# A change to a kernel

A Trainium2 kernel in Tile for eight cores. Each change is traced through the code before it is run; then its result is given, and at the end why.

## The inputs

From the reference program:

~~~python
kernel_name = 'mk_seq_preln_d1_jaxref_r4_37a244'
_drawn_inputs = setup_float32
def setup_float32(seed: int=0):
    np.random.seed(seed)
    _w = jnp.asarray
    def _L0_attn_setup():
        import jax, jax.numpy as jnp
        import numpy as np
        EPS = 1e-06
        def _feature_map(x):
            return jax.nn.elu(x) + 1.0
        key = jax.random.key(0)
        ks = jax.random.split(key, 4)
        B, L, C = (4, 2048, 256)
        s = 1.0 / np.sqrt(C)
        x = jax.random.normal(ks[0], (B, L, C), dtype=jnp.float32)
        Wq = jax.random.normal(ks[1], (C, C), dtype=jnp.float32) * s
        Wk = jax.random.normal(ks[2], (C, C), dtype=jnp.float32) * s
        Wv = jax.random.normal(ks[3], (C, C), dtype=jnp.float32) * s
        bq = jnp.zeros((C,), jnp.float32)
        bk = jnp.zeros((C,), jnp.float32)
        bv = jnp.zeros((C,), jnp.float32)
        return {'x': x, 'Wq': Wq, 'bq': bq, 'Wk': Wk, 'bk': bk, 'Wv': Wv, 'bv': bv}
    _L0_attn_in = _L0_attn_setup()
    def _L0_ffn_setup():
        import jax, jax.numpy as jnp
        import numpy as np
        D_MODEL = 256
        NUM_EXPERTS = 8
        HIDDEN = 1024
        TOP_K = 2
        key = jax.random.key(0)
        ks = jax.random.split(key, 6)
        x = jax.random.normal(ks[0], (2, 256, D_MODEL), dtype=jnp.float32)
        gate_w = jax.random.normal(ks[1], (NUM_EXPERTS, D_MODEL), dtype=jnp.float32) * (1.0 / np.sqrt(D_MODEL))
        w1 = jax.random.normal(ks[2], (NUM_EXPERTS, HIDDEN, D_MODEL), dtype=jnp.float32) * (1.0 / np.sqrt(D_MODEL))
        b1 = jax.random.normal(ks[3], (NUM_EXPERTS, HIDDEN), dtype=jnp.float32) * 0.01
        w2 = jax.random.normal(ks[4], (NUM_EXPERTS, D_MODEL, HIDDEN), dtype=jnp.float32) * (1.0 / np.sqrt(HIDDEN))
        b2 = jax.random.normal(ks[5], (NUM_EXPERTS, D_MODEL), dtype=jnp.float32) * 0.01
        return {'x': x, 'gate_w': gate_w, 'w1': w1, 'b1': b1, 'w2': w2, 'b2': b2}
    _L0_ffn_in = _L0_ffn_setup()
    _d = {'L0_attn_x': _L0_attn_in['x'], 'L0_attn_Wq': _L0_attn_in['Wq'], 'L0_attn_bq': _L0_attn_in['bq'], 'L0_attn_Wk': _L0_attn_in['Wk'], 'L0_attn_bk': _L0_attn_in['bk'], 'L0_attn_Wv': _L0_attn_in['Wv'], 'L0_attn_bv': _L0_attn_in['bv'], 'L0_ffn_gate_w': _L0_ffn_in['gate_w'], 'L0_ffn_w1': _L0_ffn_in['w1'], 'L0_ffn_b1': _L0_ffn_in['b1'], 'L0_ffn_w2': _L0_ffn_in['w2'], 'L0_ffn_b2': _L0_ffn_in['b2']}
    _x0 = _d['L0_attn_x']
    _d['L0_attn_x'] = jax.random.normal(jax.random.fold_in(jax.random.key(0), 1), (1, 4096, 256), dtype=_x0.dtype)
    del _x0
    return _d
def setup_float32(seed=0):
    import zlib
    import numpy as np
    out = dict(_drawn_inputs(seed))
    spreads = {'L0_attn_bq': (0.0, 0.8), 'L0_attn_bk': (0.0, 0.8), 'L0_attn_bv': (0.0, 0.1)}
    factors = {'L0_attn_Wq': 2.801, 'L0_ffn_b1': 8.0, 'L0_ffn_b2': 8.0}
    for name, (base, spread) in spreads.items():
        noise = np.random.default_rng([zlib.crc32(name.encode()), seed]).standard_normal(out[name].shape)
        drawn = base * np.exp(spread * noise) if base else spread * noise
        out[name] = jnp.asarray(drawn.astype(out[name].dtype))
    for name, factor in factors.items():
        out[name] = (out[name] * factor).astype(out[name].dtype)
    return out
def setup_inputs():
    return {k: jnp.asarray(v).astype(jnp.bfloat16) for k, v in setup_float32(0).items()}
~~~

## The kernel

This version passes the check below.

~~~python
import ml_dtypes
import numpy as np
from concourse import mybir
import concourse.bass as bass
from concourse.libnrt import PhysicalAddress, get_dma_mask_from_physical, logical_to_physical_core_id
BF = mybir.dt.bfloat16
F16 = mybir.dt.float16
F32 = mybir.dt.float32
I32 = mybir.dt.int32
U32 = mybir.dt.uint32
ACT = mybir.ActivationFunctionType
ALU = mybir.AluOpType
ET = mybir.EngineType
AX = mybir.AxisListType
G8 = [list(range(8))]
NE = 8
def input_shard_spec():
    c = ("core_a", "core_b", "hbm")
    return {
        "L0_attn_x": (None, c, None),
        "L0_ffn_w1": (c, None, None),
        "L0_ffn_w2": (c, None, None),
    }
def kernel(tc, ins, outs):
    nc = tc.nc
    x = ins["L0_attn_x"]
    out = outs[0]
    with (
        tc.sbuf_pool(name="cst", bufs=1) as cp,
        tc.sbuf_pool(name="ovl", bufs=1) as op,
        tc.psum_pool(name="gen", bufs=6) as gp,
        tc.psum_pool(name="acc", bufs=1) as qp,
    ):
        def bank(dt=F32):
            t = gp.tile([128, 512 if dt == F32 else 1024], dt, name="bank", tag="bank")
            return t
        top = [0]
        def early(name, shape, dt):
            n = 4 if dt == F32 else 2
            for d in shape[1:]:
                n *= d
            t = op.tile(shape, dt, name=name, offset=top[0])
            top[0] += (n + 31) // 32 * 32
            assert top[0] <= 32768
            return t
        RB = 65536
        RC = RB + 16384
        manual = tc.manual_schedule()
        manual.__enter__()
        xs = early("xs", [128, 4, 256], BF)
        wkv = early("wkv", [128, 2, 512], BF)
        w1s = op.tile([128, 8, 256], BF, name="w1s", offset=RB)
        wq = early("wq", [128, 2, 256], BF)
        rows = cp.tile([96, 128], BF, name="rows")
        w2s = op.tile([128, 2, 1024], BF, name="w2s", offset=RB + 4096)
        bkv = cp.tile([128, 512], BF, name="bkv")
        bqr = cp.tile([128, 256], BF, name="bqr")
        two = cp.tile([128, 128], BF, name="two")
        ones = cp.tile([128, 128], BF, name="ones")
        nc.vector.memset(ones[:], 1.0)
        nc.vector.memset(bkv[:], 0.0)
        nc.vector.memset(bkv[0:2, 0:256], 1.0)
        nc.gpsimd.memset(bqr[:], 0.0)
        nc.gpsimd.memset(bqr[0:2, :], 1.0)
        nc.vector.memset(two[:], 0.0)
        nc.vector.memset(two[0:2, :], 1.0)
        xv = x[0].rearrange("(p i) d -> p i d", p=128)
        w1v = ins["L0_ffn_w1"][0].rearrange("(n p) d -> p n d", p=128)
        for i in range(4):
            (nc.scalar if i == 3 else nc.sync).dma_start(out=xs[:, i, :], in_=xv[:, i, :])
        nc.scalar.preload_act_table_set("natural_log_exp_and_others")
        nc.scalar.dma_start(out=bkv[0:1, 0:256], in_=ins["L0_attn_bk"][:].unsqueeze(0))
        nc.scalar.dma_start(out=bkv[0:1, 256:512], in_=ins["L0_attn_bv"][:].unsqueeze(0))
        nc.sync.dma_start(out=wkv[:, :, 0:256], in_=ins["L0_attn_Wk"].rearrange("(k p) c -> p k c", p=128))
        nc.sync.dma_start(out=w1s[:, 0:1, :], in_=w1v[:, 0:1, :])
        nc.sync.dma_start(out=wkv[:, :, 256:512], in_=ins["L0_attn_Wv"].rearrange("(k p) c -> p k c", p=128))
        nc.sync.dma_start(out=wq[:], in_=ins["L0_attn_Wq"].rearrange("(k p) c -> p k c", p=128))
        nc.sync.dma_start(out=bqr[0:1, :], in_=ins["L0_attn_bq"][:].unsqueeze(0))
        nc.sync.dma_start(out=w2s[:], in_=ins["L0_ffn_w2"][0].rearrange("(m p) h -> p m h", p=128))
        nc.sync.dma_start(out=w1s[:, 1:8, :], in_=w1v[:, 1:8, :])
        nc.sync.dma_start(out=rows[80:96, :], in_=ins["L0_ffn_gate_w"].rearrange("e (j p) -> (e j) p", p=128))
        nc.sync.dma_start(out=rows[0:64, :], in_=ins["L0_ffn_b1"].rearrange("e (j p) -> (e j) p", p=128))
        nc.sync.dma_start(out=rows[64:80, :], in_=ins["L0_ffn_b2"].rearrange("e (j p) -> (e j) p", p=128))
        one = ones[:]
        eps = cp.tile([128, 1], F32, name="eps")
        nc.vector.memset(eps[:], 1e-5)
        neg1 = cp.tile([128, 1], F32, name="neg1")
        nc.vector.memset(neg1[:], -1.0)
        dif = cp.tile([128, 128], F32, name="dif")
        nc.gpsimd.iota(dif[:], [[1, 128]], base=0, channel_multiplier=-1, allow_small_or_imprecise_dtypes=True)
        ident = cp.tile([128, 128], BF, name="ident")
        nc.vector.tensor_scalar(out=ident[:], in0=dif[:], scalar1=0.0, scalar2=None, op0=ALU.is_equal)
        vaug = early("vaug", [128, 4, 8, 33], BF)
        epr = cp.tile([128, 8, 33], BF, name="epr")
        hi = float(np.asarray(1e-6 / 128, dtype=ml_dtypes.bfloat16))
        nc.gpsimd.memset(epr[:], 0.0)
        nc.gpsimd.memset(epr[0:64, :, 32:33], hi)
        nc.gpsimd.memset(epr[64:128, :, 32:33], (1e-6 - 64 * hi) / 64)
        hdif = cp.tile([128, 4], F32, name="hdif")
        nc.gpsimd.iota(hdif[:], [[-32, 4]], base=0, channel_multiplier=1, allow_small_or_imprecise_dtypes=True)
        iota8 = cp.tile([128, 8], F32, name="iota8")
        nc.gpsimd.iota(iota8[:], [[1, 8]], base=0, channel_multiplier=0, allow_small_or_imprecise_dtypes=True)
        iota1 = cp.tile([128, 512], F16, name="iota1")
        nc.gpsimd.iota(iota1[:], [[1, 512]], base=1, channel_multiplier=0, allow_small_or_imprecise_dtypes=True)
        sid = cp.tile([128, 8], F32, name="sid")
        nc.gpsimd.iota(sid[:], [[128, 8]], base=0, channel_multiplier=1, allow_small_or_imprecise_dtypes=True)
        pm = [op.tile([128, 4, 512], BF, name=f"pm{e}", offset=32768 + 4096 * e) for e in range(NE)]
        def clear(*es):
            for e in es:
                nc.gpsimd.memset(pm[e][:].rearrange("p i c -> p (i c)").bitcast(F32), 0.0)
        clear(0, 1, 2, 3)
        pmx = cp.tile([128, 4, 1536], BF, name="pmx")
        cum = cp.tile([128, 9], F32, name="cum")
        nc.gpsimd.memset(cum[:, 0:1], 0.0)
        zer = cp.tile([128, 8], F32, name="zer")
        wte = cp.tile([128, 4, 10], BF, name="wte")
        nc.gpsimd.iota(wte[:, :, 8], [[0, 4]], base=1, channel_multiplier=1, allow_small_or_imprecise_dtypes=True)
        nc.gpsimd.iota(wte[:, :, 9], [[128, 4]], base=0, channel_multiplier=0, allow_small_or_imprecise_dtypes=True)
        nc.gpsimd.memset(zer[:], 0.0)
        ypair = qp.tile([128, 2, 512], F32, name="ypair")
        ypsum = [ypair[:, m, :] for m in range(2)]
        wide = ones[:].unsqueeze(1).to_broadcast([128, 4, 128])
        for u in range(7):
            nc.tensor.matmul(ypsum[u % 2][:].rearrange("p (a c) -> p a c", a=4), lhsT=one, rhs=wide, start=True, stop=True)
        def rstd(out, tmp, var):
            nc.scalar.activation(out=tmp, in_=var, func=ACT.Ln, bias=eps[:])
            nc.scalar.activation(out=out, in_=tmp, func=ACT.Exp, scale=-0.5)
        st = cp.tile([128, 4, 6], F32, name="st")
        mv = cp.tile([128, 4, 2], F32, name="mv")
        lnv = cp.tile([128, 4], F32, name="lnv")
        rs = cp.tile([128, 4], F32, name="rs")
        xn = early("xn", [128, 4, 256], BF)
        xnt = early("xnt", [128, 2, 512], BF)
        tbs = [bank(BF) for _ in range(2)]
        kps = [bank() for _ in range(2)]
        vps = [bank() for _ in range(2)]
        sqx = cp.tile([128, 256], F32, name="sqx")
        sx = cp.tile([128, 2], F32, name="sx")
        mx2 = cp.tile([128, 1], F32, name="mx2")
        for c, f in enumerate((ACT.Copy, ACT.Square)):
            nc.scalar.activation(out=sqx[:], in_=xs[:, 3, :], func=f, accum_out=sx[:, c:c + 1])
        for i in range(2):
            nc.vector.bn_stats(out=st[:, i, :], in_=xs[:, i, :])
        for i in range(2):
            nc.vector.bn_aggr(out=mv[:, i, :], in_=st[:, i, :])
        nc.vector.scalar_tensor_tensor(out=mx2[:], in0=sx[:, 0:1], scalar=1.0 / 65536.0, in1=sx[:, 0:1], op0=ALU.mult, op1=ALU.mult)
        nc.vector.bn_stats(out=st[:, 2, :], in_=xs[:, 2, :])
        nc.vector.scalar_tensor_tensor(out=mv[:, 3, 1:2], in0=sx[:, 1:2], scalar=1.0 / 256.0, in1=mx2[:], op0=ALU.mult, op1=ALU.subtract)
        nc.vector.bn_aggr(out=mv[:, 2, :], in_=st[:, 2, :])
        nc.vector.tensor_scalar(out=mv[:, 3, 0:1], in0=sx[:, 0:1], scalar1=1.0 / 256.0, scalar2=None, op0=ALU.mult)
        pieces = [(0, 1), (1, 2), (2, 4), (4, 6), (6, 8)]
        w1o = [op.tile([128, 2, hi - lo, 128], BF, name=f"w1o{lo}", offset=RB + 8192 + 512 * lo) for lo, hi in pieces]
        w2o = op.tile([128, 2048], BF, name="w2o", offset=RB + 12288)
        rstd(rs[:, 0:2], lnv[:, 0:2], mv[:, 0:2, 1])
        def bias(ts, b, c):
            nc.tensor.matmul(ts[b][:].rearrange("p (i c) -> p i c", i=2), lhsT=two[:], rhs=bkv[:, c:c + 256].unsqueeze(1).to_broadcast([128, 2, 256]), start=True, stop=False, skip_group_check=True)
        def project(ts, b, c):
            for u in range(2):
                for k in range(2):
                    nc.tensor.matmul(ts[b][:, u * 256:(u + 1) * 256], lhsT=xnt[:, k, b * 256 + u * 128:b * 256 + (u + 1) * 128], rhs=wkv[:, k, c:c + 256], start=False, stop=(k == 1), skip_group_check=True)
        def turn_xn(b):
            for u in range(2):
                for k in range(2):
                    nc.tensor.transpose(tbs[b][:, k * 256 + u * 128:k * 256 + u * 128 + 128], xn[:, 2 * b + u, k * 128:(k + 1) * 128], ident[:])
        bias(kps, 0, 0)
        bias(kps, 1, 0)
        rstd(rs[:, 2:4], lnv[:, 2:4], mv[:, 2:4, 1])
        ex = [early(f"ex{b}", [128, 512], BF) for b in range(2)]
        kf = early("kf", [128, 4, 256], BF)
        for i in range(4):
            nc.vector.tensor_scalar(out=xn[:, i, :], in0=xs[:, i, :], scalar1=mv[:, i, 0:1], scalar2=rs[:, i:i + 1], op0=ALU.subtract, op1=ALU.mult)
        for k in range(2):
            nc.tensor.transpose(tbs[0][:, k * 128:(k + 1) * 128], xn[:, 0, k * 128:(k + 1) * 128], ident[:])
        for k in range(2):
            nc.tensor.matmul(ypsum[1][:, k * 128:(k + 1) * 128], lhsT=xn[:, 1, k * 128:(k + 1) * 128], rhs=ident[:], start=True, stop=True)
        bias(vps, 0, 256)
        for k in range(2):
            nc.tensor.matmul(ypsum[0][:, k * 128:(k + 1) * 128], lhsT=w1s[:, 0, k * 128:(k + 1) * 128], rhs=ident[:], start=True, stop=True)
        turn_xn(1)
        bias(vps, 1, 256)
        for u, src in enumerate((tbs[0], ypsum[1])):
            nc.scalar.activation(out=xnt[:, :, u * 128:(u + 1) * 128], in_=src[:, 0:256].rearrange("p (k t) -> p k t", k=2), func=ACT.Copy)
        nc.vector.tensor_copy(out=xnt[:, :, 256:512], in_=tbs[1][:, 0:512].rearrange("p (k t) -> p k t", k=2))
        nc.vector.tensor_copy(out=w1o[0][:].rearrange("p k j t -> p (k j t)"), in_=ypsum[0][:, 0:256])
        upper = cp.tile([128, 128], BF, name="upper")
        nc.vector.tensor_scalar(out=upper[:], in0=dif[:], scalar1=0.0, scalar2=None, op0=ALU.is_gt)
        nc.vector.memset(vaug[:, :, :, 32:33], 1.0)
        hge = cp.tile([128, 4], F32, name="hge")
        nc.vector.tensor_scalar(out=hge[:], in0=hdif[:], scalar1=0.0, scalar2=None, op0=ALU.is_ge)
        hmask = cp.tile([128, 4], F32, name="hmask")
        nc.vector.scalar_tensor_tensor(out=hmask[:], in0=hdif[:], scalar=32.0, in1=hge[:], op0=ALU.is_lt, op1=ALU.mult)
        kvg = early("kvg", [128, 8, 66], F32)
        w1g = [cp.tile([128, 8, 256 * (hi - lo)], BF, name=f"w1g{lo}") for lo, hi in pieces]
        w2g = [cp.tile([128, 8, 1024], BF, name=f"w2g{b}") for b in range(2)]
        coll = tc.collective(replica_groups=G8, shared_outs=[kvg[:], *[w[:] for w in w1g + w2g]], sems=8)
        cc = coll.__enter__()
        incs = {}
        def send(n, dst, src):
            incs[n] = (cc.sems[n], cc.remote_dma_broadcast_einops(dst, src, remote_sem=cc.sems[n], repeat="R p f -> S p R f"), dst)
        def recv(n):
            sem, inc, dst = incs[n]
            cc.wait_inc(sem, inc, acquire=[dst])
        send(1, w1g[0][:], w1o[0][:].rearrange("p k j t -> p (k j t)"))
        clear(4, 5)
        for ts, c in ((kps, 0), (vps, 256)):
            for b in range(2):
                project(ts, b, c)
        for b in range(2):
            nc.scalar.activation(out=ex[b][:], in_=kps[b][:], func=ACT.Exp, bias=neg1[:])
            nc.vector.scalar_tensor_tensor(out=kf[:, 2 * b:2 * b + 2, :].rearrange("p i c -> p (i c)"), in0=ex[b][:], scalar=1.0, in1=kps[b][:], op0=ALU.min, op1=ALU.max)
        for b in range(2):
            nc.scalar.activation(out=vaug[:, 2 * b:2 * b + 2, :, 0:32], in_=vps[b][:].rearrange("p (i h c) -> p i h c", i=2, h=8), func=ACT.Copy)
        qf = [early(f"qf{h}", [128, 512], BF) for h in range(2)]
        exq = [early(f"exq{hh}", [128, 512], BF) for hh in range(2)]
        qps = []
        def query(hh):
            ps = bank()
            qps.append(ps)
            nc.tensor.matmul(ps[:].rearrange("p (a c) -> p a c", a=4), lhsT=bqr[:, hh * 128:(hh + 1) * 128], rhs=wide, start=True, stop=False)
            for k in range(2):
                nc.tensor.matmul(ps[:], lhsT=wq[:, k, hh * 128:(hh + 1) * 128], rhs=xnt[:, k, :], start=False, stop=(k == 1))
            nc.scalar.activation(out=exq[hh][:], in_=ps[:], func=ACT.Exp, bias=neg1[:])
        query(0)
        kvp = ypsum[1]
        for i in range(4):
            for hh in range(2):
                nc.tensor.matmul(kvp[:, hh * 256:hh * 256 + 132], lhsT=kf[:, i, hh * 128:(hh + 1) * 128], rhs=vaug[:, i, 4 * hh:4 * hh + 4, :].rearrange("p h c -> p (h c)"), start=(i == 0 and hh == 0), stop=(i == 3), skip_group_check=True)
        query(1)
        kvc = cp.tile([128, 2, 33], F32, name="kvc")
        kvv = kvp[:].rearrange("p (h c) -> p h c", h=2)
        for b in range(4):
            nc.vector.tensor_copy(out=kvc[32 * b:32 * b + 32, :, :], in_=kvv[32 * b:32 * b + 32, :, 33 * b:33 * b + 33])
        send(0, kvg[:], kvc[:].rearrange("p h c -> p (h c)"))
        def turn_w1(q, copy):
            lo, hi = pieces[q]
            n = hi - lo
            ps = bank(BF)
            for k in range(2):
                for j in range(n):
                    c = (k * n + j) * 128
                    nc.tensor.transpose(ps[:, c:c + 128], w1s[:, lo + j, k * 128:(k + 1) * 128], ident[:])
            flat = w1o[q][:].rearrange("p k j t -> p (k j t)")
            copy(flat, ps[:, 0:256 * n])
            send(1 + q, w1g[q][:], flat)
        def act_copy(out, in_):
            nc.scalar.activation(out=out, in_=in_, func=ACT.Copy)
        def dve_copy(out, in_):
            nc.vector.tensor_copy(out=out, in_=in_)
        nc.vector.scalar_tensor_tensor(out=qf[0][:], in0=exq[0][:], scalar=1.0, in1=qps[0][:], op0=ALU.min, op1=ALU.max)
        turn_w1(1, dve_copy)
        turn_w1(2, dve_copy)
        nc.vector.scalar_tensor_tensor(out=qf[1][:], in0=exq[1][:], scalar=1.0, in1=qps[1][:], op0=ALU.min, op1=ALU.max)
        turn_w1(3, act_copy)
        turn_w1(4, act_copy)
        ps = bank(BF)
        nc.tensor.transpose(ps[:, 0:96], rows[:], ident[0:96, 0:96])
        smf = cp.tile([128, 96], F32, name="smf")
        gt = cp.tile([128, 2, 8], BF, name="gt")
        nc.vector.tensor_copy(out=gt[:], in_=ps[:, 80:96].rearrange("p (e k) -> p k e", k=2))
        nc.scalar.activation(out=smf[:], in_=ps[:, 0:96], func=ACT.Copy)
        def turn_w2(q, n):
            ps = bank(BF)
            for j in range(n):
                for m in range(2):
                    c = j * 256 + m * 128
                    nc.tensor.transpose(ps[:, c:c + 128], w2s[:, m, (2 * q + j) * 128:(2 * q + j + 1) * 128], ident[:])
            return ps[:, 0:256 * n]
        tb = bank(BF)
        for i in range(4):
            for k in range(2):
                nc.tensor.transpose(tb[:, k * 512 + i * 128:k * 512 + i * 128 + 128], xs[:, i, k * 128:(k + 1) * 128], ident[:])
        xt = early("xt", [128, 2, 512], BF)
        act_copy(xt[:].rearrange("p k t -> p (k t)"), tb[:])
        t1 = turn_w2(0, 4)
        sgp = bank()
        for k in range(2):
            nc.tensor.matmul(sgp[:, 0:8], lhsT=one, rhs=gt[:, k, :], start=(k == 0), stop=(k == 1))
        sgn = cp.tile([128, 8], F32, name="sgn")
        gc = cp.tile([128, 2, 8], F32, name="gc")
        gs = cp.tile([128, 2, 2, 8], BF, name="gs")
        nc.scalar.activation(out=sgn[:], in_=sgp[:, 0:8], func=ACT.Copy, scale=-1.0 / 256.0)
        act_copy(w2o[:, 0:1024], t1)
        nc.gpsimd.tensor_tensor(out=gc[:], in0=gt[:], in1=sgn[:].unsqueeze(1).to_broadcast([128, 2, 8]), op=ALU.add)
        nc.gpsimd.tensor_copy(out=gs[:, 0, :, :], in_=gc[:])
        nc.gpsimd.tensor_tensor(out=gs[:, 1, :, :], in0=gc[:], in1=gs[:, 0, :, :], op=ALU.subtract)
        send(6, w2g[0][:], w2o[:, 0:1024])
        aps = [bank() for _ in range(4)]
        for ps in aps:
            nc.tensor.matmul(ps[:, 0:264], lhsT=one, rhs=epr[:].rearrange("p h c -> p (h c)"), start=True, stop=False, skip_group_check=True)
        recv(0)
        gps = ypsum
        kvs = cp.tile([128, 66], F32, name="kvs")
        nc.vector.tensor_reduce(out=kvs[:], in_=kvg[:].rearrange("p r c -> p c r"), axis=AX.X, op=ALU.add)
        bd = cp.tile([128, 2, 4, 33], BF, name="bd")
        nc.vector.tensor_tensor(
            out=bd[:],
            in0=kvs[:].rearrange("p (h c) -> p h c", h=2).unsqueeze(2).to_broadcast([128, 2, 4, 33]),
            in1=hmask[:].unsqueeze(1).unsqueeze(3).to_broadcast([128, 2, 4, 33]),
            op=ALU.mult,
        )
        attn = early("attn", [128, 4, 256], BF)
        x1 = cp.tile([128, 4, 256], F32, name="x1")
        rden = cp.tile([128, 4, 8], F32, name="rden")
        at = early("at", [128, 2, 512], BF)
        st2 = cp.tile([128, 4, 6], F32, name="st2")
        mv2 = cp.tile([128, 4, 2], F32, name="mv2")
        mx = cp.tile([128, 4, 8], F32, name="mx")
        ix = cp.tile([128, 4, 8], U32, name="ix")
        def attend(i):
            for hh in range(2):
                nc.tensor.matmul(aps[i][:, hh * 132:(hh + 1) * 132], lhsT=qf[hh][:, i * 128:(i + 1) * 128], rhs=bd[:, hh, :, :].rearrange("p b c -> p (b c)"), start=False, stop=True, skip_group_check=True)
        def invert(i):
            den = aps[i][:, 0:264].rearrange("p (h c) -> p h c", c=33)[:, :, 32]
            if i < 2:
                nc.vector.reciprocal(out=rden[:, i, :], in_=den)
            else:
                nc.scalar.activation(out=rden[:, i, :], in_=den, func=ACT.Ln)
        def normal(i):
            pv = aps[i][:, 0:264].rearrange("p (h c) -> p h c", c=33)
            nc.vector.tensor_tensor(out=attn[:, i, :].rearrange("p (h c) -> p h c", c=32), in0=pv[:, :, 0:32], in1=rden[:, i, :].unsqueeze(2).to_broadcast([128, 8, 32]), op=ALU.mult)
            if i == 3:
                nc.vector.bn_stats(out=st2[:, 0, :], in_=x1[:, 0, :])
            (nc.vector if i == 3 else nc.gpsimd).tensor_tensor(out=x1[:, i, :], in0=xs[:, i, :], in1=attn[:, i, :], op=ALU.add)
        def stats2(i):
            nc.vector.bn_stats(out=st2[:, i, :], in_=x1[:, i, :])
            nc.vector.bn_aggr(out=mv2[:, i, :], in_=st2[:, i, :])
        sq = cp.tile([128, 256], F32, name="sq")
        sums = cp.tile([128, 2, 2], F32, name="sums")
        m2 = cp.tile([128, 2], F32, name="m2")
        def sums2(i):
            nc.scalar.activation(out=sq[:], in_=x1[:, i, :], func=ACT.Copy, accum_out=sums[:, 0, i - 2:i - 1])
            nc.scalar.activation(out=sq[:], in_=x1[:, i, :], func=ACT.Square, accum_out=sums[:, 1, i - 2:i - 1])
        def gate(i):
            tb = bank(BF)
            for k in range(2):
                nc.tensor.transpose(tb[:, k * 128:k * 128 + 128], attn[:, i, k * 128:(k + 1) * 128], ident[:])
            nc.scalar.activation(out=at[:, :, i * 128:(i + 1) * 128], in_=tb[:, 0:256].rearrange("p (k t) -> p k t", k=2), func=ACT.Copy)
        def gate1(i):
            for k in range(2):
                for c in range(2):
                    nc.tensor.matmul(gps[i // 2][:, (i % 2) * 8:(i % 2) * 8 + 8], lhsT=at[:, k, i * 128:(i + 1) * 128], rhs=gs[:, c, k, :], start=False, stop=(k == 1 and c == 1), skip_group_check=True)
        def top2(b):
            for u in range(2):
                nc.vector.max(out=mx[:, 2 * b + u, :], in_=gps[b][:, u * 8:(u + 1) * 8])
            for u in range(2):
                nc.vector.max_index(out=ix[:, 2 * b + u, :], in_max=mx[:, 2 * b + u, :], in_values=gps[b][:, u * 8:(u + 1) * 8])
        for i in range(4):
            attend(i)
        def gate0():
            for i in range(4):
                for k in range(2):
                    for c in range(2):
                        nc.tensor.matmul(gps[i // 2][:, (i % 2) * 8:(i % 2 + 1) * 8], lhsT=xt[:, k, i * 128:(i + 1) * 128], rhs=gs[:, c, k, :], start=(i % 2 == 0 and k == 0 and c == 0), stop=False, skip_group_check=True)
        scratch = bank()
        def fill(n):
            for _ in range(n):
                nc.tensor.matmul(scratch[:].rearrange("p (a c) -> p a c", a=4), lhsT=one, rhs=wide, start=True, stop=True)
        for i in range(4):
            invert(i)
        nc.scalar.activation(out=rden[:, 2:4, :], in_=rden[:, 2:4, :], func=ACT.Exp, scale=-1.0)
        for i in range(4):
            normal(i)
        clear(6, 7)
        nc.gpsimd.memset(pmx[:, 0:2, 0:1024].bitcast(F32), 0.0)
        gate(0)
        gate0()
        gate(1)
        gate(2)
        gate1(0)
        gate(3)
        gate1(1)
        fill(1)
        gate1(2)
        gate1(3)
        sums2(3)
        sums2(2)
        nc.vector.bn_aggr(out=mv2[:, 0, :], in_=st2[:, 0, :])
        top2(0)
        top2(1)
        sel = cp.tile([128, 4, 2, 8], BF, name="sel")
        nc.vector.tensor_tensor(out=sel[:], in0=iota8[:].unsqueeze(1).unsqueeze(1).to_broadcast([128, 4, 2, 8]), in1=ix[:, :, 0:2].unsqueeze(3).to_broadcast([128, 4, 2, 8]), op=ALU.is_equal)
        ss = cp.tile([128, 4, 8], BF, name="ss")
        nc.vector.tensor_tensor(out=ss[:], in0=sel[:, :, 0, :], in1=sel[:, :, 1, :], op=ALU.add)
        fill(4)
        rk = bank()
        nc.tensor.matmul(rk[:, 0:32], lhsT=upper[:], rhs=ss[:].rearrange("p i e -> p (i e)"), start=True, stop=False, skip_group_check=True)
        for i in range(4):
            hi = 6 if i < 2 else 5
            nc.tensor.matmul(rk[:, (i + 1) * 8:hi * 8].rearrange("p (i e) -> p i e", e=8), lhsT=one, rhs=ss[:, i:i + 1, :].to_broadcast([128, hi - 1 - i, 8]), start=False, stop=(i == 3), skip_group_check=True)
        t2 = [turn_w2(2, 2), turn_w2(3, 2)]
        scratch = bank()
        fill(5)
        stats2(1)
        dl = cp.tile([128, 4], F32, name="dl")
        lnv2 = cp.tile([128, 4], F32, name="lnv2")
        rs2 = cp.tile([128, 4], F32, name="rs2")
        rsel = cp.tile([128, 4, 8], F32, name="rsel")
        nc.vector.scalar_tensor_tensor(out=m2[:], in0=sums[:, 0, :], scalar=1.0 / 65536.0, in1=sums[:, 0, :], op0=ALU.mult, op1=ALU.mult)
        nc.vector.tensor_scalar(out=mv2[:, 2:4, 0], in0=sums[:, 0, :], scalar1=1.0 / 256.0, scalar2=None, op0=ALU.mult)
        nc.vector.scalar_tensor_tensor(out=rsel[:], in0=rk[:, 0:32].rearrange("p (i e) -> p i e", e=8), scalar=1.0, in1=ss[:], op0=ALU.add, op1=ALU.mult)
        nc.vector.scalar_tensor_tensor(out=mv2[:, 2:4, 1], in0=sums[:, 1, :], scalar=1.0 / 256.0, in1=m2[:], op0=ALU.mult, op1=ALU.subtract)
        nc.vector.tensor_tensor_scan(out=cum[:, 1:9], data0=rk[:, 32:40], data1=zer[:], initial=0.0, op0=ALU.add, op1=ALU.add)
        cnt = cp.tile([128, 24], I32, name="cnt")
        nc.vector.tensor_scalar(out=cnt[:, 0:16], in0=rk[:, 32:48], scalar1=1.0, scalar2=None, op0=ALU.max)
        nc.vector.tensor_copy(out=cnt[:, 16:24], in_=cum[:, 0:8])
        rstd(rs2[:], lnv2[:], mv2[:, :, 1])
        xn2 = [cp.tile([128, 256], BF, name=f"xn2_{i}") for i in range(4)]
        nmr = cp.tile([128, 4], F32, name="nmr")
        dls = cp.tile([128, 4], F32, name="dls")
        e21 = cp.tile([128, 4], F32, name="e21")
        def onehot0(i):
            w = 128 * (i + 1)
            nc.vector.tensor_scalar(out=pm[0][:, i, 0:w], in0=iota1[:, 0:w], scalar1=rsel[:, i, 0:1], scalar2=None, op0=ALU.is_equal)
        onehot0(0)
        onehot0(1)
        nc.vector.scalar_tensor_tensor(out=nmr[:], in0=mv2[:, :, 0], scalar=-1.0, in1=rs2[:], op0=ALU.mult, op1=ALU.mult)
        for i in range(2):
            nc.scalar.activation(out=xn2[i][:], in_=x1[:, i, :], func=ACT.Identity, bias=nmr[:, i:i + 1], scale=rs2[:, i:i + 1])
        act_copy(w2o[:, 1024:1536], t2[0])
        onehot0(2)
        onehot0(3)
        for i in (2, 3):
            nc.vector.tensor_scalar(out=xn2[i][:], in0=x1[:, i, :], scalar1=mv2[:, i, 0:1], scalar2=rs2[:, i:i + 1], op0=ALU.subtract, op1=ALU.mult)
        engs = (ET.PE, ET.Activation, ET.DVE)
        eng = {ET.PE: nc.tensor, ET.Activation: nc.scalar, ET.DVE: nc.vector}
        why = "counts are sums of 512 zeros and ones"
        sr = {}
        _, ns = nc.values_load_multi_w_load_instructions(cnt[0:1, 0:16], engines=engs, min_val=1, max_val=512, skip_runtime_bounds_check_because=why)
        for en in engs:
            for g in range(2 if en == ET.Activation else 4):
                for e in range(4 * g, 4 * g + 4):
                    sr[en, e] = eng[en].shape_register(e)
                eng[en].move_shape([sr[en, e] for e in range(4 * g, 4 * g + 4)], [[(1, ns[e])] for e in range(4 * g, 4 * g + 4)])
        _, offr = nc.values_load_multi_w_load_instructions(cnt[0:1, 16:24], engines=(ET.Activation, ET.DVE, ET.Pool), min_val=0, max_val=1024, skip_runtime_bounds_check_because=why)
        def pe(ap, e):
            return ap.shape_from_register(sr[ET.PE, e])
        def ac(ap, e):
            return ap.shape_from_register(sr[ET.Activation, e])
        def dv(ap, e):
            return ap.shape_from_register(sr[ET.DVE, e])
        for q in range(5):
            recv(1 + q)
        def onehot(e):
            for i in range(4 if e else 0):
                u = e if i > 1 else 8 + e
                nc.vector.tensor_scalar(out=dv(pm[e][:, i, :], u), in0=dv(iota1[:], u), scalar1=rsel[:, i, e:e + 1], scalar2=None, op0=ALU.is_equal)
            nc.gpsimd.tensor_copy(out=pmx[:, 0:2, bass.ds(offr[e], 256)], in_=pm[e][:, 0:2, 0:256])
            nc.gpsimd.tensor_copy(out=pmx[:, 2:4, bass.ds(offr[e], 512)], in_=pm[e][:, 2:4, :])
        xg = cp.tile([128, NE, 2, 512], BF, name="xg")
        hs = [op.tile([128, 8, 512], BF, name=f"h{e}", offset=8192 * e if e < 6 else RC + 8192 * (e - 6)) for e in range(NE)]
        def gather(e):
            for m in range(2):
                ps = ypsum[m]
                for i in (2, 3, 0, 1):
                    u = e if i > 1 else 8 + e
                    nc.tensor.matmul(pe(ps[:], u), lhsT=xn2[i][:, m * 128:(m + 1) * 128], rhs=pe(pm[e][:, i, :], u), start=(i == 2), stop=(i == 1), skip_group_check=True)
                if not e:
                    nc.scalar.activation(out=ac(xg[:, e, m, :], e), in_=ac(ps[:], e), func=ACT.Copy)
            if e:
                nc.scalar.activation(out=ac(xg[:, e, :, :], 8 + e), in_=ac(ypair[:], 8 + e), func=ACT.Copy)
        def layer1(e):
            h = hs[e]
            for j in range(8):
                if j == 4 and e == 0:
                    gather(1)
                ps = bank()
                for k in range(2):
                    q = (0, 1, 2, 2, 3, 3, 4, 4)[j]
                    lo, hi = pieces[q]
                    c = (k * (hi - lo) + j - lo) * 128
                    nc.tensor.matmul(pe(ps[:], e), lhsT=w1g[q][:, e, c:c + 128], rhs=pe(xg[:, e, k, :], e), start=(k == 0), stop=(k == 1))
                b = smf[:, e * 8 + j:e * 8 + j + 1]
                if j in ((0, 1, 3, 5, 7) if e < 6 else (0, 2, 4, 6)):
                    nc.scalar.activation(out=ac(h[:, j, :], e), in_=ac(ps[:], e), func=ACT.Relu, bias=b)
                else:
                    nc.vector.tensor_scalar(out=dv(h[:, j, :], e), in0=dv(ps[:], e), scalar1=b, scalar2=0.0, op0=ALU.add, op1=ALU.max)
        wt = cp.tile([128, 4, 2], F32, name="wt")
        dn = cp.tile([128, 4], F32, name="dn")
        wa = cp.tile([128, 2, 4, 8], F32, name="wa")
        ge = cp.tile([128, 2, 8, 8], F32, name="ge")
        own = cp.tile([128, 8, 8], F32, name="own")
        def weigh():
            nc.vector.tensor_tensor(out=dl[:], in0=mx[:, :, 1], in1=mx[:, :, 0], op=ALU.subtract)
            nc.vector.tensor_tensor(out=dls[:], in0=dl[:], in1=rs2[:], op=ALU.mult)
            nc.scalar.activation(out=e21[:], in_=dls[:], func=ACT.Exp)
            for c in range(2):
                nc.vector.tensor_tensor(out=ge[:, c, :, :], in0=sid[:].unsqueeze(2).to_broadcast([128, 8, 8]), in1=cum[:, c:c + 8].unsqueeze(1).to_broadcast([128, 8, 8]), op=ALU.is_ge)
        def weigh2():
            nc.vector.tensor_scalar(out=dn[:], in0=e21[:], scalar1=1.0, scalar2=None, op0=ALU.add)
            nc.vector.reciprocal(out=wt[:, :, 0], in_=dn[:])
            nc.vector.tensor_tensor(out=wt[:, :, 1], in0=e21[:], in1=wt[:, :, 0], op=ALU.mult)
        def weigh3():
            for c in range(2):
                nc.vector.tensor_tensor(out=wa[:, c, :, :], in0=sel[:, :, c, :], in1=wt[:, :, c:c + 1].to_broadcast([128, 4, 8]), op=ALU.mult)
            nc.vector.tensor_tensor(out=wte[:, :, 0:8], in0=wa[:, 0, :, :], in1=wa[:, 1, :, :], op=ALU.add)
            nc.vector.tensor_tensor(out=own[:], in0=ge[:, 0, :, :], in1=ge[:, 1, :, :], op=ALU.subtract)
        onehot(0)
        gather(0)
        act_copy(w2o[:, 1536:2048], t2[1])
        for g in range(2, 4):
            es = range(4 * g, 4 * g + 4)
            for e in es:
                sr[ET.Activation, e] = nc.scalar.shape_register(e)
            nc.scalar.move_shape([sr[ET.Activation, e] for e in es], [[(1, ns[e - 8]), (512, 2)] for e in es])
        send(7, w2g[1][:], w2o[:, 1024:2048])
        onehot(1)
        for e in range(NE):
            if e + 2 < NE:
                onehot(e + 2)
            layer1(e)
            if e in (1, 2, 3):
                (weigh, weigh2, weigh3)[e - 1]()
            if e + 2 < NE:
                gather(e + 2)
        recv(6)
        recv(7)
        coll.__exit__(None, None, None)
        ys = [op.tile([128, 1536], BF, name=f"ys{m}", offset=RB + 8192 + 3072 * m) for m in range(2)]
        pwt = op.tile([128, 8, 512], BF, name="pwt", offset=RB)
        wsl = cp.tile([128, 8], F32, name="wsl")
        tid = cp.tile([128, 8], F32, name="tid")
        wsm = cp.tile([128, 8, 8], F32, name="wsm")
        yb = [ypsum, [bank(), bank()]]
        nc.scalar.activation(out=yb[1][0][:].rearrange("p (a c) -> p a c", a=4), in_=wide, func=ACT.Copy)
        nc.vector.memset(yb[1][1][:], 0.0)
        every = [op.tile([128, 7, 256], BF, name=f"every{b}", offset=8192 * (b + 1)) for b in range(4)]
        wps = bank()
        order = [1, 2, 3, 4, 5, 6, 7, 0]
        for n, e in enumerate(order):
            for m in range(2):
                for j in range(8):
                    c = (j % 4) * 256 + m * 128
                    nc.tensor.matmul(pe(yb[n % 2][m][:], e), lhsT=w2g[j // 4][:, e, c:c + 128], rhs=pe(hs[e][:, j, :], e), start=(j == 0), stop=(j == 7))
                    if n in (2, 3):
                        t, i = divmod((n - 2) * 16 + m * 8 + j, 4)
                        nc.tensor.matmul(wps[:, t * 10:t * 10 + 10], lhsT=pmx[:, i, t * 128:(t + 1) * 128], rhs=wte[:, i, :], start=(t == 0 and i == 0), stop=(i == 3), skip_group_check=True)
                b = smf[:, 64 + e * 2 + m:65 + e * 2 + m]
                dst = ys[m][:, bass.ds(offr[e], 512)] if e else dv(ys[m][:, 0:512], 0)
                src = yb[n % 2][m][:] if e else dv(yb[n % 2][m][:], 0)
                if m == (1 if n == 6 else 0) and n < 7 or n in (4, 5):
                    nc.scalar.activation(out=dst, in_=src, func=ACT.Identity, bias=b)
                else:
                    nc.vector.tensor_scalar(out=dst, in0=src, scalar1=b, scalar2=None, op0=ALU.add)
            if n == 3:
                pw = wps[:, 0:80].rearrange("p (s e) -> p s e", e=10)
                nc.vector.tensor_reduce(out=tid[:], in_=pw[:, :, 8:10], axis=AX.X, op=ALU.add)
                nc.vector.tensor_tensor(out=wsm[:], in0=pw[:, :, 0:8], in1=own[:], op=ALU.mult)
                nc.vector.tensor_reduce(out=wsl[:], in_=wsm[:], axis=AX.X, op=ALU.add)
            for q in {3: range(3), 4: (3, 4), 7: (5, 6, 7)}.get(n, ()):
                nc.vector.tensor_scalar(out=pwt[:, q, :], in0=iota1[:], scalar1=tid[:, q:q + 1], scalar2=wsl[:, q:q + 1], op0=ALU.is_equal, op1=ALU.mult)
        yn = op.tile([128, 2, 8, 128], BF, name="yn", offset=40960)
        for m in range(2):
            for g in range(2):
                ps = bank(BF)
                for u in range(4):
                    nc.tensor.transpose(ps[:, u * 128:(u + 1) * 128], ys[m][:, (4 * g + u) * 128:(4 * g + u + 1) * 128], ident[:])
                (dve_copy if m else act_copy)(yn[:, m, 4 * g:4 * g + 4, :], ps[:, 0:512].rearrange("p (s t) -> p s t", s=4))
        res = [cp.tile([128, 256], BF, name=f"res{i}") for i in range(4)]
        for m in range(2):
            for s in range(8):
                nc.tensor.matmul(ypsum[m][:, 0:128], lhsT=pwt[:, s, 0:128], rhs=yn[:, m, s, :], start=(s == 0), stop=(s == 7))
            nc.vector.tensor_tensor(out=res[0][:, m * 128:(m + 1) * 128], in0=x1[:, 0, m * 128:(m + 1) * 128], in1=ypsum[m][:, 0:128], op=ALU.add)
        ob = [None] + [bank() for _ in range(3)]
        for i in range(1, 4):
            for s in range(8):
                nc.tensor.matmul(ob[i][:, 0:256].rearrange("p (m d) -> p m d", m=2), lhsT=pwt[:, s, i * 128:(i + 1) * 128], rhs=yn[:, :, s, :], start=(s == 0), stop=(s == 7))
            nc.vector.tensor_tensor(out=res[i][:], in0=x1[:, i, :], in1=ob[i][:, 0:256], op=ALU.add)
        manual.__exit__(None, None, None)
        def home(arm):
            lg, node = arm.logical, arm.node_id_4
            to = logical_to_physical_core_id(lg - lg % 8, node, trn_type="TRN2")
            return lg % 8, PhysicalAddress.from_phys(to, node_id=node), to
        def mask(lg, node):
            a = logical_to_physical_core_id(lg, node, trn_type="TRN2")
            b = logical_to_physical_core_id(lg - lg % 8, node, trn_type="TRN2")
            return get_dma_mask_from_physical(a, b)
        with tc.collective(replica_groups=G8, shared_outs=[w[:] for w in every], sems=4) as cc:
            ov = out[0].rearrange("(r p i) d -> p r i d", r=8, p=128)
            for arm in tc.SwitchCoreId([ET.Pool, ET.SP], n=512):
                r, pa, to = home(arm)
                if r:
                    for i in range(4):
                        cc.remote_dma(every[i][:, r - 1, :], res[i][:], remote_sem=cc.sems[i], pid=pa.pnc, routing_id=pa.rid, dma_engine_mask=mask(arm.logical, arm.node_id_4))
                else:
                    cc.wait_entry_barrier(synchronizes=[w[:] for w in every])
                    total = sum(mask(arm.logical + q, arm.node_id_4).bit_count() for q in range(1, 8))
                    for i in range(4):
                        cc.wait_inc(cc.sems[i], total, acquire=[every[i][:]])
                    for i in range(5):
                        if i < 4:
                            nc.sync.dma_start(out=ov[:, 0, i, :], in_=res[i][:])
                        if i:
                            nc.sync.dma_start(out=ov[:, 1:8, i - 1, :], in_=every[i - 1][:])
~~~

## The check

Each version is built for the chip and then run in the instruction-level simulator with its race detector on. The run must end, and the outputs must be finite and agree with the reference within bounds. A version can fail by a data race, a semaphore race, a deadlock, NaN or inf, wrong values, a read of memory that it has not written, or a refusal by the build. The simulator fills memory that was never written with NaN and refuses most reads of bytes that still belong to an earlier tile. Tile gives a tile its slot at its first write; tiles of one tag take their slots in the order in which the code first writes them, while other ready work may be reordered; a deadlock over slots is found when the kernel is built.

## Change 1, to the kernel above

~~~diff
--- before.py
+++ after.py
@@ -117,8 +117,7 @@
         nc.gpsimd.iota(wte[:, :, 8], [[0, 4]], base=1, channel_multiplier=1, allow_small_or_imprecise_dtypes=True)
         nc.gpsimd.iota(wte[:, :, 9], [[128, 4]], base=0, channel_multiplier=0, allow_small_or_imprecise_dtypes=True)
         nc.gpsimd.memset(zer[:], 0.0)
-        ypair = qp.tile([128, 2, 512], F32, name="ypair")
-        ypsum = [ypair[:, m, :] for m in range(2)]
+        ypsum = [qp.tile([128, 512], F32, name=f"ypsum{m}", offset=2048 * m) for m in range(2)]
         wide = ones[:].unsqueeze(1).to_broadcast([128, 4, 128])
         for u in range(7):
             nc.tensor.matmul(ypsum[u % 2][:].rearrange("p (a c) -> p a c", a=4), lhsT=one, rhs=wide, start=True, stop=True)
@@ -448,9 +447,10 @@
             nc.gpsimd.tensor_copy(out=pmx[:, 2:4, bass.ds(offr[e], 512)], in_=pm[e][:, 2:4, :])
         xg = cp.tile([128, NE, 2, 512], BF, name="xg")
         hs = [op.tile([128, 8, 512], BF, name=f"h{e}", offset=8192 * e if e < 6 else RC + 8192 * (e - 6)) for e in range(NE)]
+        gsum = ypsum
         def gather(e):
             for m in range(2):
-                ps = ypsum[m]
+                ps = ypair[:, m, :] if e else gsum[m]
                 for i in (2, 3, 0, 1):
                     u = e if i > 1 else 8 + e
                     nc.tensor.matmul(pe(ps[:], u), lhsT=xn2[i][:, m * 128:(m + 1) * 128], rhs=pe(pm[e][:, i, :], u), start=(i == 2), stop=(i == 1), skip_group_check=True)
@@ -496,6 +496,7 @@
             nc.vector.tensor_tensor(out=own[:], in0=ge[:, 0, :, :], in1=ge[:, 1, :, :], op=ALU.subtract)
         onehot(0)
         gather(0)
+        ypair = qp.tile([128, 2, 512], F32, name="ypair", offset=0)
         act_copy(w2o[:, 1536:2048], t2[1])
         for g in range(2, 4):
             es = range(4 * g, 4 * g + 4)
@@ -512,6 +513,10 @@
                 (weigh, weigh2, weigh3)[e - 1]()
             if e + 2 < NE:
                 gather(e + 2)
+            if e == 6:
+                ypsum = [qp.tile([128, 512], F32, name=f"y2psum{m}", offset=2048 * m) for m in range(2)]
+                for m in range(2):
+                    nc.tensor.matmul(ypsum[m][:].rearrange("p (a c) -> p a c", a=4), lhsT=one, rhs=wide, start=True, stop=True)
         recv(6)
         recv(7)
         coll.__exit__(None, None, None)
~~~

### Trace

1. Hunks in order.
 - Hunk 1: the single `ypair` tile of `qp` (two banks, `[128, 2, 512]` F32) becomes two tiles, `ypsum0` at offset 0 and `ypsum1` at offset 2048.
 - Hunk 2: `gsum = ypsum`; `gather(e)` takes `gsum[m]` for e = 0 and `ypair[:, m, :]` otherwise.
 - Hunk 3: a new `ypair` at offset 0, 4096 bytes, is made after `gather(0)`.
 - Hunk 4: after `layer1(6)`, `ypsum` is rebound to `y2psum0` and `y2psum1` at offsets 0 and 2048, and one matmul writes each.
 No semaphore changes.

2. Space and tile form. `gp` holds 6 banks. In `qp` the highest end is 2048 + 2048 = 4096, or 0 + 4096 for `ypair`, so two banks: 8 × 2 KiB in all, exactly the PSUM size. Every `qp` tile names an offset, so none is placed freely. Offsets that overlap are already the form of `op` (`hs` over `pm`, `every` over `hs`). Each half starts on a bank boundary, so a 512-column fp32 output stays in one bank.

3. Names. Does `gather(0)` read `ypair` before it is bound? `ps = ypair[:, m, :] if e else gsum[m]` does not evaluate the first arm for e = 0, and the copy of `ypair[:]` stands under `if e:`. `gather(1)` first runs inside `layer1(0)` at j = 4, after the binding. Closed. Other uses of `ypsum` before the rebinding (`kvp`, `gps`, the transposing matmuls) hold the old tiles; `yb = [ypsum, ...]` and the residual matmuls run after e = 6 and get the `y2psum` tiles.

4. First tiles to `ypair`. Old accessors are the seven warm-up matmuls, the transposing matmuls and their copies, `kvp`, `gps` with `top2`, and `gather(0)`. After `gather(0)`, is an old tile still touched? `gate1` and `top2` are called earlier, and `gsum` is used only for e = 0. The last readers are the ScalarE copies into `xg[:, 0, m, :]`. The first `ypair` write, in `gather(1)`, waits for the releases. `layer1(0)` already needs those copies for j = 0, so the wait closes no cycle.

5. Does `ypair` get read beyond what it wrote, now that no full-width warm-up covers this tile? For e = 1 the first matmul is i = 2 with u = 1, so it writes ns[1] columns with `start`; i = 3 adds over the same width, i = 0 and 1 over ns[9], the count of the first two token blocks, which is no larger. The reader is `ac(ypair[:], 8 + e)`, whose ScalarE register was loaded with `[(1, ns[e - 8]), (512, 2)]`: for index 9, ns[1] columns in each of 2 banks. Written and read widths agree exactly. A zero count is raised to 1 by `ALU.max` for both. The move for g = 2 and 3 precedes `gather(1)`. For e = 4 and e = 7 the same sums hold, and any leftover columns are not read.

6. Accumulation bits. The Trainium skill's PSUM page says `first_mm` clears the bits of the whole 2 KiB bank over the quadrants written, and later matmuls add where set. Each m has its own bank, so starting m = 1 does not clear m = 0. The i = 3, 0, 1 matmuls add into columns that i = 2 has just set.

7. `ypair` to `y2psum`. `gather(7)` is called at e = 5; `layer1(6)` follows, then the new matmuls. Could these overwrite `ypair` while ScalarE still copies e = 7? They are first writes of tiles over its bytes, so they wait for its release, which follows that copy. The copy waits only on `gather(7)` matmuls, earlier on the PE queue, and ScalarE reaches it after the relus of `layer1(5)`. `layer1(6)` relus come later on ScalarE and their matmuls precede the new ones. No cycle. `layer1(7)` needs the copy anyway.

8. Second layer reads. For n = 0, e = 1, `src = yb[0][m][:]` reads all 512 columns, while the matmuls write only ns[1]. The added matmul writes `p (a c)` with a = 4, c = 128: all 512 columns, value 128, finite. `one` and `wide` are bf16 SBUF operands, legal for TensorE. The surplus lands in `ys` beyond offr[e] + ns[e]. Order 1 to 7 overwrites it with the next expert, and e = 0 comes last with register width. Expert 7's surplus starts at or beyond 1024 unless counts were clipped, as in the original, and only columns to 1023 are transposed.

9. The end. `ypsum[m][:, 0:128]` starts a fresh group with s = 0 after the `y2psum` readers of n = 6. Same-tile order is tracked as for any tile.

10. Weighing. No fault was found. The riskiest new access is the wide read of `y2psum` in the second layer; the full-width matmul under `if e == 6` closes it. Next is the copy of the fresh `ypair`, closed by equal register widths. The residual doubt is the offset form in a PSUM pool, which no printed line exercises. The forecast is that the version passes.

Verdict before the run: it passes the check (chance of passing: 84 in 100).

### Result

The version passed the check.

## Why change 1 passed

A near version deadlocked:

~~~text
concourse.bass_interp.DeadlockException: Deadlock detected!
Tile ypair_183 (needed by I-725, InstMatmult from kernel.py::456) is waiting for a slot of tag 'offset=0 bytes=4096 bufs=1 align_bytes=32' of pool 'acc' (bufs=1); live tiles on the bytes of that tag's free slots: ypsum0_184, ypsum1_185.
If tiles on the same bytes must be live at the same time, give one of them other bytes, for example with offset= or a larger ring window.
Core 0, ins I-726, InstMatmult from kernel.py::456 deadlocked waiting for instruction I-725, InstMatmult from kernel.py::456 to start in instruction I-726
[cut]
~~~

From that version to this one:

~~~diff
--- before.py
+++ after.py
@@ -118,5 +118,4 @@
         nc.gpsimd.iota(wte[:, :, 9], [[128, 4]], base=0, channel_multiplier=0, allow_small_or_imprecise_dtypes=True)
         nc.gpsimd.memset(zer[:], 0.0)
-        ypair = qp.tile([128, 2, 512], F32, name="ypair", offset=0)
         ypsum = [qp.tile([128, 512], F32, name=f"ypsum{m}", offset=2048 * m) for m in range(2)]
         wide = ones[:].unsqueeze(1).to_broadcast([128, 4, 128])
@@ -449,7 +448,8 @@
         xg = cp.tile([128, NE, 2, 512], BF, name="xg")
         hs = [op.tile([128, 8, 512], BF, name=f"h{e}", offset=8192 * e if e < 6 else RC + 8192 * (e - 6)) for e in range(NE)]
+        gsum = ypsum
         def gather(e):
             for m in range(2):
-                ps = ypair[:, m, :] if e else ypsum[m]
+                ps = ypair[:, m, :] if e else gsum[m]
                 for i in (2, 3, 0, 1):
                     u = e if i > 1 else 8 + e
@@ -497,4 +497,5 @@
         onehot(0)
         gather(0)
+        ypair = qp.tile([128, 2, 512], F32, name="ypair", offset=0)
         act_copy(w2o[:, 1536:2048], t2[1])
         for g in range(2, 4):
@@ -513,4 +514,8 @@
             if e + 2 < NE:
                 gather(e + 2)
+            if e == 6:
+                ypsum = [qp.tile([128, 512], F32, name=f"y2psum{m}", offset=2048 * m) for m in range(2)]
+                for m in range(2):
+                    nc.tensor.matmul(ypsum[m][:].rearrange("p (a c) -> p a c", a=4), lhsT=one, rhs=wide, start=True, stop=True)
         recv(6)
         recv(7)
~~~

The easiest place to break is the reuse of the same two PSUM banks by three sets of tiles: `ypsum0`/`ypsum1`, then `ypair`, then `y2psum0`/`y2psum1`. Tiles on shared bytes must have lives that do not interleave.

Here they do not. `ypair = qp.tile(...)` stands after `gather(0)`, the last user of the old halves, and `gsum` keeps those halves for e = 0 only. After `gather(7)`, called at e = 5, nothing touches `ypair` but its copy into `xg`; then `if e == 6:` makes new tiles, which the second layer and the residual sums use through `ypsum`.

The near version kept one pair of halves for the whole kernel. `gather(1)` needed `ypair`, while the second layer (`yb = [ypsum, ...]`) still had later uses of the same halves. Their release had to follow those uses, which depend on the gathers. The message says so: `ypair_183`, needed by I-725, waits for a slot while `ypsum0_184` and `ypsum1_185` are live on those bytes. The rule, from that message, is that two tiles on the same bytes cannot be live together.

The full-width matmul into each `y2psum` tile also fills the columns that `src = yb[n % 2][m][:]` reads past the count. That line's need is not run.

On a chip. No chip run of this version is shown, and a pass in the simulator leaves that open.

The trace in hindsight. The forecast was right. Steps 4 and 7 decided it: the old halves end with `gather(0)`, and `ypair` ends before the new tiles' first writes. Step 8 closes the unwritten columns.

Step 8 is false in "Expert 7's surplus starts at or beyond 1024 unless counts were clipped": `offr[7]` is the sum of the first seven counts, and the surplus starts at `offr[7] + ns[7]`, which is 1024 when no count is zero, since 512 tokens choose two experts each. A count raised from 0 to 1 can only move it up, so the "unless" has no case.

The result settles the doubt over `offset=` in a PSUM pool.

To carry over. When tiles at overlapping offsets replace one tile, list each tile's first write and last use, and check that a name used again later is a new tile rather than one still live. Also check that a fresh tile is written over every column a full-width read takes.
